# A change to a kernel

A Trainium2 kernel in raw Bass. Each change is traced through the code before it is run; then its result is given, and at the end why.

## The inputs

From the reference program:

~~~python
kernel_name = 'mk_seq_postln_d2_jaxref_r8_af3cf1'
~~~

The reference program's inputs, by name, type and shape:

~~~text
L0_attn_hidden_states: float32 [2, 1024, 128]
L0_attn_in_proj_w: float32 [512, 128]
L0_attn_conv_w: float32 [256, 4]
L0_attn_conv_b: float32 [256]
L0_attn_out_proj_w: float32 [128, 256]
L0_attn_log_dt: float32 [256]
L0_attn_A_re: float32 [256, 16]
L0_attn_A_im: float32 [256, 16]
L0_attn_C_re: float32 [256, 16]
L0_attn_C_im: float32 [256, 16]
L0_attn_D_skip: float32 [256]
L0_ffn_router_w: float32 [128, 64]
L0_ffn_router_b: float32 [64]
L0_ffn_w1: float32 [64, 128, 32]
L0_ffn_b1: float32 [64, 32]
L0_ffn_w2: float32 [64, 32, 128]
L0_ffn_b2: float32 [64, 128]
L0_ffn_sw1: float32 [2, 128, 256]
L0_ffn_sb1: float32 [2, 256]
L0_ffn_sw2: float32 [2, 256, 128]
L0_ffn_sb2: float32 [2, 128]
L1_attn_norm1_w: float32 [128]
L1_attn_norm2_w: float32 [128]
L1_attn_g_wq: float32 [128, 128]
L1_attn_g_kv_down: float32 [128, 32]
L1_attn_g_k_up: float32 [32, 32]
L1_attn_g_v_up: float32 [32, 32]
L1_attn_g_wo: float32 [128, 128]
L1_attn_l_wq: float32 [128, 128]
L1_attn_l_wk: float32 [128, 32]
L1_attn_l_wv: float32 [128, 32]
L1_attn_l_wo: float32 [128, 128]
L1_ffn_Wr: float32 [128, 8]
L1_ffn_br: float32 [8]
L1_ffn_W1: float32 [8, 128, 512]
L1_ffn_W2: float32 [8, 512, 128]
~~~

## The kernel

This version passes the check below. Parts that the changes do not touch are left out, as marked.

~~~python
import numpy as np
from contextlib import ExitStack
import concourse.bass as bass
from concourse import mybir
B, L, DM = 2, 1024, 128
T = B * L
CH = 512
NCH = T // CH
DIN, NST = 256, 16
MH = DIN // 128
Q = 32
NJ = L // Q
GC = 8
NG = MH * 32 // GC
E1, H1, ES, HS1 = 64, 32, 2, 256
KB1 = E1 * H1 // 128
KBS = ES * HS1 // 128
E2, FF2 = 8, 512
H, KVH, HD, LAT, WIN = 16, 4, 8, 32, 32
QL = 128 - WIN
NL = -(-L // QL)
LP = WIN + NL * QL
NQT = L // 128
NT = T // 128
EPS_LN, EPS_RMS = 1e-5, 1e-6
MAGIC = 12582912.0
TWO_PI = 6.283185
C1, C2 = 6.28125, 0.0019350051879882812
C3 = 2 * np.pi - C1 - C2
LOG2E, LN2H, LN2L = 1.4426950408889634, 0.693359375, -2.12194440e-4
K_Q31, K_MRE, K_MIM, K_LROW, K_JROW, K_SEL = 0, 1, 2, 3, 36, 68
K_MEAN, K_HEAD, K_DEN, K_ID, K_CAUS, K_BAND, K_N = 72, 200, 328, 456, 584, 712, 808
def constants():
# ... lines 34 to 64 left out
    first = np.tile(np.arange(E2, 0, -1, dtype=np.float32), (128, NT))
# ... lines 66 to 70 left out
def lay_out(x):
# ... lines 72 to 113 left out
    a["r2_b"] = np.tile(x["L1_ffn_br"], (128, 1))
# ... lines 115 to 118 left out
def spread(ap, axis, n):
    dims = [list(d) for d in ap.ap]
    return bass.AP(tensor=ap.tensor, offset=ap.offset, ap=dims[:axis] + [[0, n]] + dims[axis:])
def build(nc, dram, out, stages=99):
    f32, bf16, i32 = mybir.dt.float32, mybir.dt.bfloat16, mybir.dt.int32
    ALU, ACT, AX = mybir.AluOpType, mybir.ActivationFunctionType, mybir.AxisListType
    ADD, SUB, MUL = ALU.add, ALU.subtract, ALU.mult
    stack = ExitStack()
    def sem(name):
        return stack.enter_context(nc.semaphore(name))
    def sb(name, shape, dt=f32):
        return stack.enter_context(nc.sbuf_tensor(name, shape, dt))
    with stack:
        cst = sb("cst", [128, K_N])
        X = sb("X", [128, T])
        xn = sb("xn", [128, B, LP])
        work = sb("work", [128, 4 * T + 256])
        dev, sq, y0 = (work[:, n * T:(n + 1) * T] for n in range(3))
        arena = sb("arena", [128, 33000])
        wts = {name: sb("w_" + name, list(dram[name].shape)) for name in dram
               if name.split("_")[0] in ("r1", "m1", "norm", "g", "l", "r2", "sel2", "first")
               and name != "m1_w2"}
        two = [stack.enter_context(nc.psum_tensor(f"banks{i}", [128, 2, CH], f32)) for i in range(4)]
        two_banks = [two[0], two[1]]
        bank = [two[i // 2][:, i % 2, :] for i in range(8)]
        def place(at, *shape, dt=f32):
            n = int(np.prod(shape))
            words = n // (2 if dt == bf16 else 1)
            assert at + words <= 33000, (at, shape)
            v = arena[:, at:at + words]
            if dt != f32:
                v = v.bitcast(dt)
            names = "abcd"[:len(shape)]
            return v.rearrange(f"p ({' '.join(names)}) -> p {' '.join(names)}",
                               **{k: s for k, s in zip(names, shape)})
        def const(at, n, rows=128):
            return cst[0:rows, at:at + n]
        chain = {}
        def link(eng, ins):
            s = chain[eng.engine]
            s[1] += 1
            ins.then_inc(s[0], 1)
            eng.wait_ge(s[0], s[1])
# ... lines 162 to 171 left out
        normed = sem("normed")
        def tok(c):
            return slice(c * CH, (c + 1) * CH)
        def xn_tok(c):
            return xn[:, c // 2, WIN + c % 2 * CH:WIN + (c % 2 + 1) * CH]
        def pe_norm(pe, k, rms):
            if not rms:
                for c in range(NCH):
                    pe.wait_ge(resid_ready, NCH * resid_index[k] + c + 1)
                    pe.matmul(bank[c][:, :], const(K_MEAN, 128), X[:, tok(c)], start=True, stop=True)\
                        .then_inc(mean_ready, 1)
            for c in range(NCH):
                pe.wait_ge(square_ready, NCH * k + c + 1)
                pe.matmul(bank[4 + c][:, :], const(K_MEAN, 128), sq[:, tok(c)], start=True, stop=True)\
                    .then_inc(var_ready, 1)
        def act_norm(act, k, rms):
# ... lines 188 to 194 left out
                    act.wait_ge(dev_ready, ln_index[k] * NCH + c + 1)
                act.activation(sq[:, tok(c)], X[:, tok(c)] if rms else dev[:, tok(c)], ACT.Square)\
                    .then_inc(square_ready, 1)
            for c in range(NCH):
                act.wait_ge(var_ready, NCH * k + c + 1)
                link(act, act.activation(y0[:, tok(c)], bank[4 + c][:, :], ACT.Ln,
                                         bias=eps[:, rms:rms + 1]))
                act.activation(y0[:, tok(c)], y0[:, tok(c)], ACT.Exp, scale=-0.5).then_inc(guess_ready, 1)
        def rsqrt_step(dve, guess, square, tmp, eps_value):
            link(dve, dve.scalar_tensor_tensor(tmp, guess, -0.5, guess, MUL, MUL))
            link(dve, dve.scalar_tensor_tensor(tmp, square, eps_value, tmp, ADD, MUL))
            link(dve, dve.scalar_tensor_tensor(guess, tmp, 1.5, guess, ADD, MUL))
# ... lines 207 to 222 left out
        eps = sb("eps", [128, 2])
# ... lines 224 to 235 left out
        EU = place(at, 64, 32); at += 2048
        EV = place(at, 64, 32); at += 2048
        F1 = place(at, 64, Q + 1); at += 64 * (Q + 1)
        F2 = place(at, 64, Q + 1); at += 64 * (Q + 1)
        TP = place(at, 64, Q); at += 2048
# ... lines 241 to 255 left out
        kd = nc.dram_tensor("taps", (4, 64, 64), f32, kind="Internal").ap()
# ... lines 257 to 340 left out
        def lookup(act, n, dst, src, func, **kw):
            act.wait_ge(tables, n)
            act.activation(dst, src, func, **kw).then_inc(looked_up, 1)
# ... lines 344 to 376 left out
        def to_turns(dve, f, w, k):
            link(dve, dve.tensor_scalar(k, w, 1 / (2 * np.pi), MAGIC, MUL, ADD))
            link(dve, dve.tensor_scalar(k, k, MAGIC, None, SUB))
            for part in (C1, C2, C3):
                link(dve, dve.scalar_tensor_tensor(w, k, -part, w, MUL, ADD))
            return dve.tensor_scalar(f, w, 1 / (2 * np.pi), None, MUL)
        def wrap(dve, v, k):
            link(dve, dve.tensor_scalar(k, v, MAGIC, MAGIC, ADD, SUB))
            link(dve, dve.tensor_tensor(v, v, k, SUB))
# ... lines 386 to 426 left out
            def cmul(re, im, ar, ai, br, bi, conj):
                link(dve, dve.tensor_tensor(t1, ar, br, MUL))
                link(dve, dve.tensor_tensor(t2, ai, bi, MUL))
                link(dve, dve.tensor_tensor(re, t1, t2, ADD if conj else SUB))
                link(dve, dve.tensor_tensor(t1, ai, br, MUL))
                link(dve, dve.tensor_tensor(t2, ar, bi, MUL))
                link(dve, dve.tensor_tensor(im, t1, t2, SUB if conj else ADD))
# ... lines 434 to 479 left out
        def act_tables(act):
            a1, f1, v1 = (w[:, 0:1024].rearrange("p (c n) -> p c n", n=NST) for w in tmpw[:3])
            mag1, s1, h1 = (w[:, 1024:2048].rearrange("p (c n) -> p c n", n=NST) for w in tmpw[:3])
            lookup(act, 1, SN2, FR2, ACT.Sin, scale=TWO_PI)
            lookup(act, 1, SH2, FR2, ACT.Sin, scale=TWO_PI / 2)
            lookup(act, 3, s1, v1, ACT.Sin, scale=TWO_PI)
            lookup(act, 3, h1, v1, ACT.Sin, scale=TWO_PI / 2)
            lookup(act, 3, mag1, a1, ACT.Exp, scale=q31)
        def act_tables2(act):
            v2, m2, s2, h2 = (w.rearrange("p (c l) -> p c l", l=Q + 1) for w in tmpw)
            lookup(act, 6, m2, m2, ACT.Exp)
            lookup(act, 6, s2, v2, ACT.Sin, scale=TWO_PI)
            lookup(act, 6, h2, v2, ACT.Sin, scale=TWO_PI / 2)
            act.wait_ge(tables, 7)
            act.activation(cos_j, sin_j, ACT.Sin, scale=TWO_PI / 2).then_inc(looked_up, 1)
            act.wait_ge(looked_up, 9)
            act.activation(sin_j, sin_j, ACT.Sin, scale=TWO_PI).then_inc(looked_up, 1)
# ... lines 497 to 578 left out
        def sp_moe1(sp):
            names = [n for n in wts]
            for n in names:
                sp.dma_start(wts[n][:, :], dram[n]).then_inc(m1_in, 16)
            sp.wait_ge(y_ready, NG)
            sp.dma_start(m1_w2, dram["m1_w2"].rearrange("p (a b) -> p a b", b=128)).then_inc(late_in, 16)
            sp.dma_start(sel1_f, dram["sel1"].rearrange("p (a b) -> p a b", b=128)).then_inc(late_in, 16)
# ... lines 586 to 593 left out
            def turn(g):
                if g == 0:
                    pe.wait_ge(cw_ready, 1)
                if g >= 2:
                    pe.wait_ge(cwt_split, g - 1)
                for t in range(4 * g, 4 * g + 4):
                    ins = pe.transpose(bank[3 + g % 2][:, 128 * (t % 4):128 * (t % 4) + 128],
                                       cw2[:, t].rearrange("p a e -> p (a e)"), const(K_ID, 128))
                ins.then_inc(cwt_ready, 1)
# ... lines 603 to 708 left out
        q9 = [place(8448 * b, H, NL * QL, dt=bf16) for b in range(B)]
        k9 = [place(16896 + 2176 * b, KVH, LP, dt=bf16) for b in range(B)]
        vt = place(21248, B * NL, KVH, 32)
        rope = place(24064, 2, L + CH)
        parts = [place(27136 + 768 * n, 3, CH, dt=bf16) for n in range(3)]
        rot = [work[:, CH * n:CH * n + CH] for n in range(3)]
        rot2 = work[:, CH * 3:CH * 4]
        rsq = [work[:, CH * n:CH * n + CH] for n in (4, 5)]
        rgs = [work[:, CH * n:CH * n + CH] for n in (6, 7)]
        rtm = work[:, CH * 8:CH * 9]
        lat = work[0:LAT, CH * 12:CH * 16]
        probs = [work[:, 2 * CH * n:2 * CH * n + 2 * CH] for n in range(3)]
        osb = [work[:, CH * n:CH * n + CH] for n in (6, 7)]
        rec = work[:, CH * 8:CH * 9]
        onrm = [work[:, CH * n:CH * n + CH] for n in (9, 10)]
        q_dram = [nc.dram_tensor(f"q_parts{n}", (3, 128, T), bf16, kind="Internal").ap() for n in range(2)]
        k_dram = [nc.dram_tensor(f"k_parts{n}", (3, 32, T), bf16, kind="Internal").ap() for n in range(2)]
        lat_ready, lat_copied, v_ready, v_copied = (sem(n) for n in ("lat_ready", "lat_copied", "v_ready", "v_copied"))
        rope_in, pr_ready, rot_ready, rsq_ready, ms_ready, gs_ready, parts_ready = (
            sem(n) for n in ("rope_in", "pr_ready", "rot_ready", "rsq_ready", "ms_ready", "gs_ready", "parts_ready"))
        parts_out = [sem(f"parts_out{n}") for n in range(3)]
        in9 = [sem(f"relayout_in{b}") for b in range(B)]
        pads = sem("pads")
        x_in = place(30000, T)
        x_kept, x_added = sem("x_kept"), sem("x_added")
        def pool_attn(pool):
            for c in range(NCH):
                pool.wait_ge(normed, NCH + c + 1)
                pool.tensor_copy(x_in[:, tok(c)], X[:, tok(c)]).then_inc(x_kept, 1)
            for c in range(NCH):
                pool.wait_ge(x_kept, c + 1)
                pool.wait_ge(normed, NCH * 3 + c + 1)
                pool.tensor_tensor(X[:, tok(c)], X[:, tok(c)], x_in[:, tok(c)], ADD).then_inc(x_added, 1)
        scores_ready, exp_done, masked, pv_done = (sem(n) for n in ("scores_ready", "exp_done", "masked", "pv_done"))
        osb_ready, den_ready, on_ready, wo_ready, added = (
            sem(n) for n in ("osb_ready", "den_ready", "on_ready", "wo_ready", "added"))
        NIT = 1 + NCH
        sends = [KVH if i == 0 else 1 for i in range(NIT)] * 2
        slot_of = [j % 3 for j in range(2 * NIT)]
        def sent(j):
            return 16 * sum(sends[m] for m in range(j + 1) if slot_of[m] == slot_of[j])
        def item_banks(i):
            return [(4, 5), (2, 3), (0, 1), (2, 3), (0, 1)][i]
        def sp_attn(sp, n):
            if n == 0:
                sp.wait_ge(normed, 2 * NCH)
            else:
                sp.wait_ge(parts_ready, NIT)
            sp.dma_start(rope, dram["rope"][n]).then_inc(rope_in, 16)
            sp.wait_ge(pads, 1)
            for i in range(NIT):
                j = NIT * n + i
                sp.wait_ge(parts_ready, j + 1)
                p = parts[slot_of[j]]
                if i == 0:
# ... lines 764 to 766 left out
                else:
                    sp.dma_start(q_dram[n][:, :, tok(i - 1)].rearrange("a r t -> r a t"), p)\
                        .then_inc(parts_out[slot_of[j]], 16)
                if i in (2, 4):
                    b = i // 2 - 1
                    for m in range(NIT * n, j + 1):
                        sp.wait_ge(parts_out[slot_of[m]], sent(m))
                    if n == 1 and b == 0:
                        sp.wait_ge(pv_done, PG)
                    for a in range(3):
                        for c in range(3):
                            r = slice((3 * a + c) * HD, (3 * a + c) * HD + HD)
                            sp.dma_start(q9[b][r, :, 0:L], q_dram[n][c, :, L * b:L * b + L]
                                         .rearrange("(h d) t -> d h t", d=HD)).then_inc(in9[b], 16)
                            sp.dma_start(k9[b][r, :, WIN:WIN + L], k_dram[n][a, :, L * b:L * b + L]
                                         .rearrange("(h d) t -> d h t", d=HD)).then_inc(in9[b], 16)
        def v_tiles(n):
            return [(b, i) for b in range(B) for i in range(NL if n else NQT)]
        def pe_proj(pe, n):
# ... lines 786 to 800 left out
            def project(i):
                j = NIT * n + i
                b0, b1 = item_banks(i)
                if i == 2:
                    pe.wait_ge(v_copied, n + 1)
                if i >= 3:
                    pe.wait_ge(rot_ready, j - 1)
                if i == 0:
                    for w, bk in ((0, b0), (32, b1)):
                        for c in range(NCH):
                            x = lat[:, tok(c)] if n == 0 else xn_tok(c)
                            ins = pe.matmul(bank[bk][32 * c:32 * c + 32, :], kv[:, w:w + 32], x, start=True, stop=True)
                else:
                    for w, bk in ((0, b0), (128, b1)):
                        ins = pe.matmul(bank[bk][:, :], q[:, w:w + 128], xn_tok(i - 1), start=True, stop=True)
                ins.then_inc(pr_ready, 1)
            def mean_square(i):
                j = NIT * n + i
                pe.wait_ge(rsq_ready, j + 1)
                if i >= 2:
                    pe.wait_ge(parts_ready, j - 1)
                pe.matmul(bank[6 + i % 2][:, :], const(K_HEAD, 128), rsq[i % 2], start=True, stop=True)\
                    .then_inc(ms_ready, 1)
            project(0)
            project(1)
# ... lines 826 to 830 left out
        def act_proj(act, n):
            if n == 0:
                for c in range(NCH):
                    act.wait_ge(lat_ready, c + 1)
                    act.activation(lat[:, tok(c)], bank[c % 2][0:LAT, :], ACT.Copy).then_inc(lat_copied, 1)
            def squares(i):
                j = NIT * n + i
                act.wait_ge(rot_ready, j + 1)
                if i >= 2:
                    act.wait_ge(ms_ready, j - 1)
                act.activation(rsq[i % 2], rot[i % 3], ACT.Square).then_inc(rsq_ready, 1)
            squares(0)
            squares(1)
            for i in range(NIT):
                j = NIT * n + i
                act.wait_ge(ms_ready, j + 1)
                if i >= 2:
                    act.wait_ge(parts_ready, j - 1)
                link(act, act.activation(rgs[i % 2], bank[6 + i % 2][:, :], ACT.Ln, bias=eps[:, 1:2]))
                act.activation(rgs[i % 2], rgs[i % 2], ACT.Exp, scale=-0.5).then_inc(gs_ready, 1)
                if i + 2 < NIT:
                    squares(i + 2)
        def dve_proj(dve, n):
            if n == 0:
                for b in range(B):
                    dve.memset(k9[b][0:9 * HD, :, 0:WIN], 0.0)
                    dve.memset(k9[b][0:9 * HD, :, WIN + L:LP], 0.0)
                    ins = dve.memset(q9[b][0:9 * HD, :, L:NL * QL], 0.0)
                ins.then_inc(pads, 1)
            else:
                dve.wait_ge(pv_done, PG)
            link(dve, dve.memset(vt, 1.0))
            if n == 1:
                for b in range(B):
                    link(dve, dve.memset(vt[0:WIN, NL * b], 0.0))
            dve.wait_ge(v_ready, n + 1)
            nt = len(v_tiles(n))
            for t0 in range(0, nt, 16):
                m = min(16, nt - t0)
                ins = dve.tensor_copy(vt[:, t0:t0 + m, :, 0:HD], bank[t0 // 16][:, 0:32 * m]
                                      .rearrange("p (t k d) -> p t k d", k=KVH, d=HD))
            ins.then_inc(v_copied, 1)
            dve.wait_ge(rope_in, 16 * (n + 1))
            def rotate(i):
                j = NIT * n + i
                b0, b1 = item_banks(i)
                at = L if i == 0 else (i - 1) % 2 * CH
                dve.wait_ge(pr_ready, j + 1)
                if j >= 3:
                    dve.wait_ge(parts_ready, j - 2 if i >= 3 else NIT * n)
                r = rot[i % 3]
                link(dve, dve.tensor_tensor(r, bank[b0][:, :], rope[:, 0, at:at + CH], MUL))
                link(dve, dve.tensor_tensor(rot2, bank[b1][:, :], rope[:, 1, at:at + CH], MUL))
                dve.tensor_tensor(r, r, rot2, ADD).then_inc(rot_ready, 1)
            def finish(i):
                j = NIT * n + i
                r, p = rot[i % 3], parts[slot_of[j]]
                dve.wait_ge(gs_ready, j + 1)
                rsqrt_step(dve, rgs[i % 2], bank[6 + i % 2][:, :], rtm, EPS_RMS)
                link(dve, dve.tensor_tensor(r, r, rgs[i % 2], MUL))
                if j >= 3:
                    dve.wait_ge(parts_out[slot_of[j]], sent(j - 3))
                link(dve, dve.tensor_copy(p[:, 0], r))
                link(dve, dve.tensor_tensor(r, r, p[:, 0], SUB))
                link(dve, dve.tensor_copy(p[:, 1], r))
                dve.tensor_tensor(p[:, 2], r, p[:, 1], SUB).then_inc(parts_ready, 1)
            rotate(0)
            rotate(1)
            for i in range(NIT):
                if i + 2 < NIT:
                    rotate(i + 2)
                finish(i)
        def tiles(n):
            if n == 0:
                return [(b, t, t + 1) for b in range(B) for t in range(NQT)]
            return [(b, t, 1) for b in range(B) for t in range(NL)]
        def pairs(n):
            return [(o, kt, hp) for o, (b, t, nk) in enumerate(tiles(n)) for kt in range(nk) for hp in range(2)]
        PG, PL = len(pairs(0)), len(pairs(1))
        width = (128, QL)
        base_s, base_o = (0, PG), (0, len(tiles(0)))
        masks_before = (0, 2 * len(tiles(0)))
        def ends(n):
            last = {}
            for s, (o, _, _) in enumerate(pairs(n)):
                last[o] = s
            return {s: o for o, s in last.items()}
        D_COPY, D_DEN, D_OUTS = 2, 3, (9, 5)
        def wo_group(n, o):
            b, t, _ = tiles(n)[o]
            per = 4 if n == 0 else 5
            w = width[n]
            count = NQT if n == 0 else NL
            first = t // per * per
            full = t % per == per - 1 or t == count - 1
            g = sum(1 for m in range(o) if wo_full(n, m))
            return (t % per) * w, full, (L * b + first * w, min(L * b + (t + 1) * w, L * b + L)), g
        def wo_full(n, o):
            b, t, _ = tiles(n)[o]
            per = 4 if n == 0 else 5
            return t % per == per - 1 or t == (NQT if n == 0 else NL) - 1
        def pe_core(pe, n):
            P, E, TL, w = pairs(n), ends(n), tiles(n), width[n]
            wo = wts["g_o" if n == 0 else "l_o"]
            def scores(s):
                o, kt, hp = P[s]
                b, t, _ = TL[o]
                if hp == 0 and kt == 0 and t == 0:
                    pe.wait_ge(in9[b], 18 * 16 * (n + 1))
                if s == 0:
                    pe.wait_ge(parts_ready, NIT * (n + 1))
                if s >= 2:
                    pe.wait_ge(exp_done, base_s[n] + s - 1)
                for kv in (2 * hp, 2 * hp + 1):
                    k0 = WIN + 128 * kt if n == 0 else QL * t
                    out_ = bank[2 * (s % 2) + kv % 2][:, 0:4 * w].rearrange("p (h q) -> p h q", h=4)
                    ins = pe.matmul(out_, k9[b][0:9 * HD, kv, k0:k0 + 128],
                                    q9[b][0:9 * HD, 4 * kv:4 * kv + 4, w * t:w * t + w], start=True, stop=True)
                ins.then_inc(scores_ready, 1)
            def values(s):
                o, kt, hp = P[s]
                b, t, nk = TL[o]
                if kt == nk - 1:
                    pe.wait_ge(masked, masks_before[n] + 2 * o + hp + 1)
                else:
                    pe.wait_ge(exp_done, base_s[n] + s + 1)
                if kt == 0 and hp == 0 and o >= 2:
                    pe.wait_ge(osb_ready, base_o[n] + o - 1)
                tile = (NQT if n == 0 else NL) * b + (kt if n == 0 else t)
                for kv in (2 * hp, 2 * hp + 1):
                    ins = pe.matmul(bank[4 + o % 2][32 * kv:32 * kv + 32, 0:4 * w], vt[:, tile, kv, :],
                                    probs[s % 3][:, (kv % 2) * CH:(kv % 2) * CH + 4 * w],
                                    start=(kt == 0), stop=(kt == nk - 1))
                ins.then_inc(pv_done, 1)
            def denominators(o):
                pe.wait_ge(osb_ready, base_o[n] + o + 1)
                if o >= 1:
                    pe.wait_ge(on_ready, base_o[n] + o)
                pe.matmul(bank[6][:, 0:4 * w], const(K_DEN, 128), osb[o % 2][:, 0:4 * w], start=True, stop=True)\
                    .then_inc(den_ready, 1)
            def outputs(o):
                at, full, cols, g = wo_group(n, o)
                pe.wait_ge(on_ready, base_o[n] + o + 1)
                if at == 0 and g >= 1:
                    if n == 0:
                        pe.wait_ge(resid_ready, NCH * 2 + g)
                    elif (g - 1) % 3 == 0:
                        pe.wait_ge(added, (g - 1) // 3 + 1)
                    else:
                        pe.wait_ge(resid_ready, NCH * 3 + (g - 1) // 3 * 2 + (g - 1) % 3)
                for h in range(4):
                    ins = pe.matmul(bank[7][:, at:at + w], wo[:, 128 * h:128 * h + 128],
                                    onrm[o % 2][:, w * h:w * h + w], start=(h == 0), stop=(h == 3))
                ins.then_inc(wo_ready, 1)
            scores(0)
            scores(1)
            for s in range(len(P) + D_OUTS[n]):
                if s < len(P):
                    values(s)
                    if s + 2 < len(P):
                        scores(s + 2)
                if s - D_DEN in E:
                    denominators(E[s - D_DEN])
                if s - D_OUTS[n] in E:
                    outputs(E[s - D_OUTS[n]])
        def act_core(act, n):
            P, E, w = pairs(n), ends(n), width[n]
            for s in range(len(P) + D_COPY):
                if s < len(P):
                    act.wait_ge(scores_ready, base_s[n] + s + 1)
                    if s >= 3:
                        act.wait_ge(pv_done, base_s[n] + s - 2)
                    k = 2 * (s % 2)
                    p = probs[s % 3].rearrange("p (k c) -> p k c", k=2)[:, :, 0:4 * w]
                    act.activation(p, two_banks[s % 2][:, :, 0:4 * w], ACT.Exp, scale=HD ** -0.5)\
                        .then_inc(exp_done, 1)
                if s - D_COPY in E:
                    o = E[s - D_COPY]
                    act.wait_ge(pv_done, base_s[n] + s - D_COPY + 1)
                    if o >= 2:
                        act.wait_ge(on_ready, base_o[n] + o - 1)
                    act.activation(osb[o % 2][:, 0:4 * w], bank[4 + o % 2][:, 0:4 * w], ACT.Copy)\
                        .then_inc(osb_ready, 1)
        def dve_core(dve, n):
            P, E, TL, w = pairs(n), ends(n), tiles(n), width[n]
            mask = const(K_CAUS, 128) if n == 0 else const(K_BAND, QL)
            for s in range(len(P) + D_OUTS[n]):
                if s < len(P) and P[s][1] == TL[P[s][0]][2] - 1:
                    dve.wait_ge(exp_done, base_s[n] + s + 1)
                    for half in range(2):
                        v = probs[s % 3][:, half * CH:half * CH + 4 * w].rearrange("p (h q) -> p h q", h=4)
                        ins = dve.tensor_tensor(v, v, spread(mask, 1, 4), MUL)
                    ins.then_inc(masked, 1)
                if s - D_DEN in E:
                    o = E[s - D_DEN]
                    dve.wait_ge(den_ready, base_o[n] + o + 1)
                    if o >= 2:
                        dve.wait_ge(wo_ready, base_o[n] + o - 1)
                    link(dve, dve.reciprocal(rec[:, 0:4 * w], bank[6][:, 0:4 * w]))
                    dve.tensor_tensor(onrm[o % 2][:, 0:4 * w], osb[o % 2][:, 0:4 * w], rec[:, 0:4 * w], MUL)\
                        .then_inc(on_ready, 1)
                if s - D_OUTS[n] in E:
                    o = E[s - D_OUTS[n]]
                    at, full, (x0, x1), g = wo_group(n, o)
                    if full:
                        dve.wait_ge(wo_ready, base_o[n] + o + 1)
                        dve.wait_ge(x_kept if n == 0 else x_added, NCH)
                        ins = dve.tensor_tensor(X[:, x0:x1], X[:, x0:x1], bank[7][:, 0:x1 - x0], ADD)
                        ins.then_inc(resid_ready if n == 0 or g % 3 > 0 else added, 1)
# ... lines 1040 to 1056 left out
            sem(n) for n in ("mb_ready", "xe_ready", "up2_ready", "gelu_done", "down2", "m2_out", "pb_ready", "pb_copied"))
        KBE = FF2 // 128
        def sp_moe2(sp):
            sp.wait_ge(pv_done, PG + 2 * NL)
            sp.dma_start(m2_w1, dram["m2_w1"]).then_inc(m2_in, 16)
            sp.dma_start(m2_w2, dram["m2_w2"].rearrange("p (a b) -> p a b", b=128)).then_inc(m2_in, 16)
        def pe_moe2(pe):
            for t in range(NT):
                pe.wait_ge(normed, NCH * 4 + t // 4 + 1)
                ins = pe.matmul(bank[0][:, 8 * t:8 * t + 8], X[:, 128 * t:128 * t + 128], r2w[:, :],
                                start=True, stop=True)
            ins.then_inc(route2_ready, 1)
            pe.wait_ge(mk_ready, 1)
            for g in range(NCH):
                if g >= 2:
                    pe.wait_ge(mt_copied, g - 1)
                for t in range(4 * g, 4 * g + 4):
                    ins = pe.transpose(bank[1 + g % 2][0:16, 128 * (t % 4):128 * (t % 4) + 128], mk2[:, t], const(K_ID, 128))
                ins.then_inc(mt_ready, 1)
            pe.wait_ge(mt_copied, NCH)
            for c in range(NCH):
                if c >= 2:
                    pe.wait_ge(pb_copied, c - 1)
                pe.matmul(bank[1 + c % 2][:, :], sel2f[:, 128 * E2:128 * E2 + 128], mt[0:16, tok(c)],
                          start=True, stop=True).then_inc(pb_ready, 1)
            pe.wait_ge(pb_copied, NCH)
            pe.wait_ge(m2_in, 32)
            def masks(n):
                c, e = n // E2, n % E2
                if n >= 1:
                    pe.wait_ge(xe_ready, n)
                pe.matmul(bank[0][:, :], selb[0:16, e, :], mtb[0:16, tok(c)], start=True, stop=True)\
                    .then_inc(mb_ready, 1)
            def up(m):
                n, k = m // KBE, m % KBE
                e = n % E2
                pe.wait_ge(xe_ready, n + 1)
                if m >= 4:
                    pe.wait_ge(gelu_done, m - 3)
                pe.matmul(bank[1 + m % 4][:, :], m2_w1[:, FF2 * e + 128 * k:FF2 * e + 128 * k + 128], xe[n % 2],
                          start=True, stop=True).then_inc(up2_ready, 1)
            def down(m):
                n, k = m // KBE, m % KBE
                c, e = n // E2, n % E2
                if e == 0 and k == 0 and c >= 2:
                    pe.wait_ge(resid_ready, NCH * 4 + c - 1)
                pe.wait_ge(gelu_done, m + 1)
                ins = pe.matmul(bank[6 + c % 2][:, :], m2_w2[:, KBE * e + k, :], ge[m % 4],
                                start=(e == 0 and k == 0), stop=(e == E2 - 1 and k == KBE - 1))
                ins.then_inc(down2, 1)
            masks(0)
            masks(1)
            M = NCH * E2 * KBE
            up(0)
            up(1)
            up(2)
            for m in range(M):
                if m + 3 < M:
                    up(m + 3)
                if m % KBE == 0 and m // KBE + 2 < NCH * E2:
                    masks(m // KBE + 2)
                down(m)
        def act_moe2(act):
            act.wait_ge(sig_in, 1)
            act.activation(rt, rt, ACT.Sigmoid).then_inc(sig_out, 1)
            for m in range(NCH * E2 * KBE):
                act.wait_ge(up2_ready, m + 1)
                if m >= 4:
                    act.wait_ge(down2, m - 3)
                act.activation(ge[m % 4], bank[1 + m % 4][:, :], ACT.Gelu).then_inc(gelu_done, 1)
# ... lines 1127 to 1146 left out
            def result(c):
                dve.wait_ge(m2_out_at(c)[0], m2_out_at(c)[1])
                t = pbx[:, tok(c)]
                link(dve, dve.tensor_tensor(t, t, bank[6 + c % 2][:, :], MUL))
                dve.tensor_tensor(X[:, tok(c)], X[:, tok(c)], t, ADD).then_inc(resid_ready, 1)
# ... lines 1152 to 1160 left out
        def m2_out_at(c):
            return down2, KBE * E2 * (c + 1)
# ... lines 1163 to 1183 left out
        def _(pool):
            if stages >= 3:
                pool_attn(pool)
# ... lines 1187 to 1238 left out
def kernel(**inputs):
    from concourse import bacc
    from concourse.bass_utils import run_bass_kernel_spmd
    nc = bacc.Bacc("TRN2", target_bir_lowering=False, num_devices=1)
    arrays = {"in_" + k: v for k, v in lay_out({k: np.asarray(v) for k, v in inputs.items()}).items()}
    dram = {k[3:]: nc.dram_tensor(k, v.shape, mybir.dt.from_np(v.dtype), kind="ExternalInput").ap()
            for k, v in arrays.items()}
    out = nc.dram_tensor("out", (DM, T), mybir.dt.float32, kind="ExternalOutput").ap()
    build(nc, dram, out)
    r = run_bass_kernel_spmd(nc, [arrays], core_ids=[0])
    return np.ascontiguousarray(np.asarray(r.results[0]["out"]).T).reshape(B, L, DM)
~~~

## The check

Each version is built for the chip and then run in the instruction-level simulator with its race detector on. The run must end, and the outputs must be finite and agree with the reference within bounds. A version can fail by a data race, a semaphore race, a deadlock, NaN or inf, wrong values, a read of memory that it has not written, or a refusal by the build. The simulator fills memory that was never written with NaN and refuses most reads of bytes that still belong to an earlier tile.

## Change 1, to the kernel above

~~~diff
--- before.py
+++ after.py
@@ -27,6 +27,7 @@
 TWO_PI = 6.283185
 C1, C2 = 6.28125, 0.0019350051879882812
 C3 = 2 * np.pi - C1 - C2
+LOG_EXP = "natural_log_exp_and_others"
 LOG2E, LN2H, LN2L = 1.4426950408889634, 0.693359375, -2.12194440e-4
 K_Q31, K_MRE, K_MIM, K_LROW, K_JROW, K_SEL = 0, 1, 2, 3, 36, 68
 K_MEAN, K_HEAD, K_DEN, K_ID, K_CAUS, K_BAND, K_N = 72, 200, 328, 456, 584, 712, 808
@@ -139,7 +140,6 @@
                if name.split("_")[0] in ("r1", "m1", "norm", "g", "l", "r2", "sel2", "first")
                and name != "m1_w2"}
         two = [stack.enter_context(nc.psum_tensor(f"banks{i}", [128, 2, CH], f32)) for i in range(4)]
-        two_banks = [two[0], two[1]]
         bank = [two[i // 2][:, i % 2, :] for i in range(8)]
         def place(at, *shape, dt=f32):
             n = int(np.prod(shape))
@@ -195,6 +195,7 @@
                     act.wait_ge(dev_ready, ln_index[k] * NCH + c + 1)
                 act.activation(sq[:, tok(c)], X[:, tok(c)] if rms else dev[:, tok(c)], ACT.Square)\
                     .then_inc(square_ready, 1)
+            act.preload_act_table_set(LOG_EXP)
             for c in range(NCH):
                 act.wait_ge(var_ready, NCH * k + c + 1)
                 link(act, act.activation(y0[:, tok(c)], bank[4 + c][:, :], ACT.Ln,
@@ -711,16 +712,16 @@
         vt = place(21248, B * NL, KVH, 32)
         rope = place(24064, 2, L + CH)
         parts = [place(27136 + 768 * n, 3, CH, dt=bf16) for n in range(3)]
-        rot = [work[:, CH * n:CH * n + CH] for n in range(3)]
-        rot2 = work[:, CH * 3:CH * 4]
-        rsq = [work[:, CH * n:CH * n + CH] for n in (4, 5)]
-        rgs = [work[:, CH * n:CH * n + CH] for n in (6, 7)]
-        rtm = work[:, CH * 8:CH * 9]
+        rot = [work[:, CH * n:CH * n + CH] for n in range(5)]
+        rot2, rtm = work[:, CH * 5:CH * 6], work[:, CH * 6:CH * 7]
+        rsq = [work[:, CH * n:CH * n + CH] for n in (7, 8)]
+        rgs = [work[:, CH * n:CH * n + CH] for n in (9, 10)]
         lat = work[0:LAT, CH * 12:CH * 16]
-        probs = [work[:, 2 * CH * n:2 * CH * n + 2 * CH] for n in range(3)]
-        osb = [work[:, CH * n:CH * n + CH] for n in (6, 7)]
-        rec = work[:, CH * 8:CH * 9]
-        onrm = [work[:, CH * n:CH * n + CH] for n in (9, 10)]
+        RING = 6
+        probs = [work[:, 2 * CH * n:2 * CH * n + 2 * CH] for n in range(RING)]
+        osb = [work[:, CH * n:CH * n + CH] for n in (12, 13)]
+        onrm = [work[:, CH * n:CH * n + CH] for n in (14, 15)]
+        rec, rec2 = place(29440, CH), place(27136, CH)
         q_dram = [nc.dram_tensor(f"q_parts{n}", (3, 128, T), bf16, kind="Internal").ap() for n in range(2)]
         k_dram = [nc.dram_tensor(f"k_parts{n}", (3, 32, T), bf16, kind="Internal").ap() for n in range(2)]
         lat_ready, lat_copied, v_ready, v_copied = (sem(n) for n in ("lat_ready", "lat_copied", "v_ready", "v_copied"))
@@ -729,17 +730,40 @@
         parts_out = [sem(f"parts_out{n}") for n in range(3)]
         in9 = [sem(f"relayout_in{b}") for b in range(B)]
         pads = sem("pads")
+        normed9, high_ready, rest_ready, mid_ready = (
+            sem(n) for n in ("item_normed", "high_ready", "rest_ready", "mid_ready"))
         x_in = place(30000, T)
         x_kept, x_added = sem("x_kept"), sem("x_added")
         def pool_attn(pool):
-            for c in range(NCH):
-                pool.wait_ge(normed, NCH + c + 1)
+            pool.wait_ge(normed, 2 * NCH)
+            for b in range(B):
+                link(pool, pool.memset(arena[64:128, 8448 * b:8448 * b + 8448], 0.0))
+                link(pool, pool.memset(arena[64:128, 16896 + 2176 * b:16896 + 2176 * b + 2176], 0.0))
+                pool.memset(k9[b][0:64, :, 0:WIN], 0.0)
+                pool.memset(k9[b][0:64, :, WIN + L:LP], 0.0)
+                pool.memset(q9[b][0:64, :, L:NL * QL], 0.0).then_inc(pads, 1)
+                pool.wait_ge(pads, b + 1)
+            for c in range(NCH):
                 pool.tensor_copy(x_in[:, tok(c)], X[:, tok(c)]).then_inc(x_kept, 1)
+            pool_parts(pool, 0)
             for c in range(NCH):
                 pool.wait_ge(x_kept, c + 1)
                 pool.wait_ge(normed, NCH * 3 + c + 1)
                 pool.tensor_tensor(X[:, tok(c)], X[:, tok(c)], x_in[:, tok(c)], ADD).then_inc(x_added, 1)
-        scores_ready, exp_done, masked, pv_done = (sem(n) for n in ("scores_ready", "exp_done", "masked", "pv_done"))
+            pool_parts(pool, 1)
+        def pool_parts(pool, n):
+            for i in range(NIT + 1):
+                if i < NIT:
+                    j = NIT * n + i
+                    pool.wait_ge(high_ready, j + 1)
+                    pool.tensor_tensor(rot[i], rot[i], parts[slot_of[j]][:, 0], SUB).then_inc(rest_ready, 1)
+                if i >= 1:
+                    j = NIT * n + i - 1
+                    pool.wait_ge(mid_ready, j + 1)
+                    pool.tensor_tensor(parts[slot_of[j]][:, 2], rot[i - 1], parts[slot_of[j]][:, 1], SUB)\
+                        .then_inc(parts_ready, 1)
+        scores_ready, exp_done, masked, pv_done, guessed = (
+            sem(n) for n in ("scores_ready", "exp_done", "masked", "pv_done", "den_guessed"))
         osb_ready, den_ready, on_ready, wo_ready, added = (
             sem(n) for n in ("osb_ready", "den_ready", "on_ready", "wo_ready", "added"))
         NIT = 1 + NCH
@@ -755,7 +779,6 @@
             else:
                 sp.wait_ge(parts_ready, NIT)
             sp.dma_start(rope, dram["rope"][n]).then_inc(rope_in, 16)
-            sp.wait_ge(pads, 1)
             for i in range(NIT):
                 j = NIT * n + i
                 sp.wait_ge(parts_ready, j + 1)
@@ -771,8 +794,9 @@
                     b = i // 2 - 1
                     for m in range(NIT * n, j + 1):
                         sp.wait_ge(parts_out[slot_of[m]], sent(m))
+                    sp.wait_ge(pads, b + 1)
                     if n == 1 and b == 0:
-                        sp.wait_ge(pv_done, PG)
+                        sp.wait_ge(pv_done, UG)
                     for a in range(3):
                         for c in range(3):
                             r = slice((3 * a + c) * HD, (3 * a + c) * HD + HD)
@@ -818,7 +842,7 @@
                 j = NIT * n + i
                 pe.wait_ge(rsq_ready, j + 1)
                 if i >= 2:
-                    pe.wait_ge(parts_ready, j - 1)
+                    pe.wait_ge(normed9, j - 1)
                 pe.matmul(bank[6 + i % 2][:, :], const(K_HEAD, 128), rsq[i % 2], start=True, stop=True)\
                     .then_inc(ms_ready, 1)
             project(0)
@@ -838,27 +862,32 @@
                 act.wait_ge(rot_ready, j + 1)
                 if i >= 2:
                     act.wait_ge(ms_ready, j - 1)
-                act.activation(rsq[i % 2], rot[i % 3], ACT.Square).then_inc(rsq_ready, 1)
+                act.activation(rsq[i % 2], rot[i], ACT.Square).then_inc(rsq_ready, 1)
+            def part(i, m):
+                j = NIT * n + i
+                act.wait_ge((normed9, rest_ready)[m], j + 1)
+                if m == 0 and j >= 3:
+                    act.wait_ge(parts_out[slot_of[j]], sent(j - 3))
+                act.activation(parts[slot_of[j]][:, m], rot[i], ACT.Copy).then_inc((high_ready, mid_ready)[m], 1)
             squares(0)
             squares(1)
-            for i in range(NIT):
-                j = NIT * n + i
-                act.wait_ge(ms_ready, j + 1)
-                if i >= 2:
-                    act.wait_ge(parts_ready, j - 1)
-                link(act, act.activation(rgs[i % 2], bank[6 + i % 2][:, :], ACT.Ln, bias=eps[:, 1:2]))
-                act.activation(rgs[i % 2], rgs[i % 2], ACT.Exp, scale=-0.5).then_inc(gs_ready, 1)
+            for i in range(NIT + 2):
+                if i < NIT:
+                    j = NIT * n + i
+                    act.wait_ge(ms_ready, j + 1)
+                    if i >= 2:
+                        act.wait_ge(normed9, j - 1)
+                    link(act, act.activation(rgs[i % 2], bank[6 + i % 2][:, :], ACT.Ln, bias=eps[:, 1:2]))
+                    act.activation(rgs[i % 2], rgs[i % 2], ACT.Exp, scale=-0.5).then_inc(gs_ready, 1)
                 if i + 2 < NIT:
                     squares(i + 2)
+                if 1 <= i <= NIT:
+                    part(i - 1, 0)
+                if i >= 2:
+                    part(i - 2, 1)
         def dve_proj(dve, n):
-            if n == 0:
-                for b in range(B):
-                    dve.memset(k9[b][0:9 * HD, :, 0:WIN], 0.0)
-                    dve.memset(k9[b][0:9 * HD, :, WIN + L:LP], 0.0)
-                    ins = dve.memset(q9[b][0:9 * HD, :, L:NL * QL], 0.0)
-                ins.then_inc(pads, 1)
-            else:
-                dve.wait_ge(pv_done, PG)
+            if n == 1:
+                dve.wait_ge(pv_done, UG)
             link(dve, dve.memset(vt, 1.0))
             if n == 1:
                 for b in range(B):
@@ -876,24 +905,18 @@
                 b0, b1 = item_banks(i)
                 at = L if i == 0 else (i - 1) % 2 * CH
                 dve.wait_ge(pr_ready, j + 1)
-                if j >= 3:
-                    dve.wait_ge(parts_ready, j - 2 if i >= 3 else NIT * n)
-                r = rot[i % 3]
+                if n:
+                    dve.wait_ge(parts_ready, NIT)
+                r = rot[i]
                 link(dve, dve.tensor_tensor(r, bank[b0][:, :], rope[:, 0, at:at + CH], MUL))
                 link(dve, dve.tensor_tensor(rot2, bank[b1][:, :], rope[:, 1, at:at + CH], MUL))
                 dve.tensor_tensor(r, r, rot2, ADD).then_inc(rot_ready, 1)
             def finish(i):
                 j = NIT * n + i
-                r, p = rot[i % 3], parts[slot_of[j]]
+                r = rot[i]
                 dve.wait_ge(gs_ready, j + 1)
                 rsqrt_step(dve, rgs[i % 2], bank[6 + i % 2][:, :], rtm, EPS_RMS)
-                link(dve, dve.tensor_tensor(r, r, rgs[i % 2], MUL))
-                if j >= 3:
-                    dve.wait_ge(parts_out[slot_of[j]], sent(j - 3))
-                link(dve, dve.tensor_copy(p[:, 0], r))
-                link(dve, dve.tensor_tensor(r, r, p[:, 0], SUB))
-                link(dve, dve.tensor_copy(p[:, 1], r))
-                dve.tensor_tensor(p[:, 2], r, p[:, 1], SUB).then_inc(parts_ready, 1)
+                dve.tensor_tensor(r, r, rgs[i % 2], MUL).then_inc(normed9, 1)
             rotate(0)
             rotate(1)
             for i in range(NIT):
@@ -904,18 +927,14 @@
             if n == 0:
                 return [(b, t, t + 1) for b in range(B) for t in range(NQT)]
             return [(b, t, 1) for b in range(B) for t in range(NL)]
-        def pairs(n):
-            return [(o, kt, hp) for o, (b, t, nk) in enumerate(tiles(n)) for kt in range(nk) for hp in range(2)]
-        PG, PL = len(pairs(0)), len(pairs(1))
+        def units(n):
+            return [(o, kt) for o, (b, t, nk) in enumerate(tiles(n)) for kt in range(nk)]
+        UG, UL = len(units(0)), len(units(1))
         width = (128, QL)
-        base_s, base_o = (0, PG), (0, len(tiles(0)))
-        masks_before = (0, 2 * len(tiles(0)))
+        base_u, base_o = (0, UG), (0, len(tiles(0)))
         def ends(n):
-            last = {}
-            for s, (o, _, _) in enumerate(pairs(n)):
-                last[o] = s
-            return {s: o for o, s in last.items()}
-        D_COPY, D_DEN, D_OUTS = 2, 3, (9, 5)
+            return {u: o for u, (o, kt) in enumerate(units(n)) if kt == tiles(n)[o][2] - 1}
+        D_COPY, D_DEN, D_GUESS, D_NORM, D_OUT = 2, 3, 4, (3, 4), (6, 6)
         def wo_group(n, o):
             b, t, _ = tiles(n)[o]
             per = 4 if n == 0 else 5
@@ -930,37 +949,37 @@
             per = 4 if n == 0 else 5
             return t % per == per - 1 or t == (NQT if n == 0 else NL) - 1
         def pe_core(pe, n):
-            P, E, TL, w = pairs(n), ends(n), tiles(n), width[n]
+            U, E, TL, w = units(n), ends(n), tiles(n), width[n]
             wo = wts["g_o" if n == 0 else "l_o"]
-            def scores(s):
-                o, kt, hp = P[s]
+            def scores(u, hp):
+                o, kt = U[u]
                 b, t, _ = TL[o]
                 if hp == 0 and kt == 0 and t == 0:
                     pe.wait_ge(in9[b], 18 * 16 * (n + 1))
-                if s == 0:
+                if u == 0:
                     pe.wait_ge(parts_ready, NIT * (n + 1))
-                if s >= 2:
-                    pe.wait_ge(exp_done, base_s[n] + s - 1)
+                else:
+                    pe.wait_ge(exp_done, 2 * (base_u[n] + u) + hp - 1)
+                k0 = WIN + 128 * kt if n == 0 else QL * t
                 for kv in (2 * hp, 2 * hp + 1):
-                    k0 = WIN + 128 * kt if n == 0 else QL * t
-                    out_ = bank[2 * (s % 2) + kv % 2][:, 0:4 * w].rearrange("p (h q) -> p h q", h=4)
-                    ins = pe.matmul(out_, k9[b][0:9 * HD, kv, k0:k0 + 128],
-                                    q9[b][0:9 * HD, 4 * kv:4 * kv + 4, w * t:w * t + w], start=True, stop=True)
+                    out_ = bank[kv][:, 0:4 * w].rearrange("p (h q) -> p h q", h=4)
+                    ins = pe.matmul(out_, k9[b][:, kv, k0:k0 + 128],
+                                    q9[b][:, 4 * kv:4 * kv + 4, w * t:w * t + w], start=True, stop=True)
                 ins.then_inc(scores_ready, 1)
-            def values(s):
-                o, kt, hp = P[s]
+            def values(u):
+                o, kt = U[u]
                 b, t, nk = TL[o]
                 if kt == nk - 1:
-                    pe.wait_ge(masked, masks_before[n] + 2 * o + hp + 1)
+                    pe.wait_ge(masked, 2 * (base_o[n] + o + 1))
                 else:
-                    pe.wait_ge(exp_done, base_s[n] + s + 1)
-                if kt == 0 and hp == 0 and o >= 2:
+                    pe.wait_ge(exp_done, 2 * (base_u[n] + u + 1))
+                if kt == 0 and o >= 2:
                     pe.wait_ge(osb_ready, base_o[n] + o - 1)
                 tile = (NQT if n == 0 else NL) * b + (kt if n == 0 else t)
-                for kv in (2 * hp, 2 * hp + 1):
+                for kv in range(KVH):
+                    p = probs[(2 * u + kv // 2) % RING]
                     ins = pe.matmul(bank[4 + o % 2][32 * kv:32 * kv + 32, 0:4 * w], vt[:, tile, kv, :],
-                                    probs[s % 3][:, (kv % 2) * CH:(kv % 2) * CH + 4 * w],
-                                    start=(kt == 0), stop=(kt == nk - 1))
+                                    p[:, kv % 2 * CH:kv % 2 * CH + 4 * w], start=(kt == 0), stop=(kt == nk - 1))
                 ins.then_inc(pv_done, 1)
             def denominators(o):
                 pe.wait_ge(osb_ready, base_o[n] + o + 1)
@@ -982,55 +1001,71 @@
                     ins = pe.matmul(bank[7][:, at:at + w], wo[:, 128 * h:128 * h + 128],
                                     onrm[o % 2][:, w * h:w * h + w], start=(h == 0), stop=(h == 3))
                 ins.then_inc(wo_ready, 1)
-            scores(0)
-            scores(1)
-            for s in range(len(P) + D_OUTS[n]):
-                if s < len(P):
-                    values(s)
-                    if s + 2 < len(P):
-                        scores(s + 2)
-                if s - D_DEN in E:
-                    denominators(E[s - D_DEN])
-                if s - D_OUTS[n] in E:
-                    outputs(E[s - D_OUTS[n]])
+            scores(0, 0)
+            scores(0, 1)
+            for u in range(len(U) + D_OUT[n]):
+                if u + 1 < len(U):
+                    scores(u + 1, 0)
+                if 1 <= u <= len(U):
+                    values(u - 1)
+                if u + 1 < len(U):
+                    scores(u + 1, 1)
+                if u - D_DEN in E:
+                    denominators(E[u - D_DEN])
+                if u - D_OUT[n] in E:
+                    outputs(E[u - D_OUT[n]])
         def act_core(act, n):
-            P, E, w = pairs(n), ends(n), width[n]
-            for s in range(len(P) + D_COPY):
-                if s < len(P):
-                    act.wait_ge(scores_ready, base_s[n] + s + 1)
-                    if s >= 3:
-                        act.wait_ge(pv_done, base_s[n] + s - 2)
-                    k = 2 * (s % 2)
-                    p = probs[s % 3].rearrange("p (k c) -> p k c", k=2)[:, :, 0:4 * w]
-                    act.activation(p, two_banks[s % 2][:, :, 0:4 * w], ACT.Exp, scale=HD ** -0.5)\
-                        .then_inc(exp_done, 1)
-                if s - D_COPY in E:
-                    o = E[s - D_COPY]
-                    act.wait_ge(pv_done, base_s[n] + s - D_COPY + 1)
+            U, E, w = units(n), ends(n), width[n]
+            for u in range(len(U) + D_GUESS):
+                for hp in range(2 if u < len(U) else 0):
+                    s = 2 * u + hp
+                    act.wait_ge(scores_ready, 2 * base_u[n] + s + 1)
+                    if s >= RING:
+                        act.wait_ge(pv_done, base_u[n] + (s - RING) // 2 + 1)
+                    p = probs[s % RING].rearrange("p (k c) -> p k c", k=2)[:, :, 0:4 * w]
+                    act.activation(p, two[hp][:, :, 0:4 * w], ACT.Exp, scale=HD ** -0.5).then_inc(exp_done, 1)
+                if n == 1 and u - D_GUESS in E:
+                    o = E[u - D_GUESS]
+                    act.wait_ge(den_ready, base_o[n] + o + 1)
+                    if o >= 1:
+                        act.wait_ge(on_ready, base_o[n] + o)
+                    link(act, act.activation(rec[:, 0:4 * w], bank[6][:, 0:4 * w], ACT.Ln))
+                    act.activation(rec[:, 0:4 * w], rec[:, 0:4 * w], ACT.Exp, scale=-1.0).then_inc(guessed, 1)
+                if u - D_COPY in E:
+                    o = E[u - D_COPY]
+                    act.wait_ge(pv_done, base_u[n] + u - D_COPY + 1)
                     if o >= 2:
                         act.wait_ge(on_ready, base_o[n] + o - 1)
                     act.activation(osb[o % 2][:, 0:4 * w], bank[4 + o % 2][:, 0:4 * w], ACT.Copy)\
                         .then_inc(osb_ready, 1)
         def dve_core(dve, n):
-            P, E, TL, w = pairs(n), ends(n), tiles(n), width[n]
-            mask = const(K_CAUS, 128) if n == 0 else const(K_BAND, QL)
-            for s in range(len(P) + D_OUTS[n]):
-                if s < len(P) and P[s][1] == TL[P[s][0]][2] - 1:
-                    dve.wait_ge(exp_done, base_s[n] + s + 1)
-                    for half in range(2):
-                        v = probs[s % 3][:, half * CH:half * CH + 4 * w].rearrange("p (h q) -> p h q", h=4)
-                        ins = dve.tensor_tensor(v, v, spread(mask, 1, 4), MUL)
-                    ins.then_inc(masked, 1)
-                if s - D_DEN in E:
-                    o = E[s - D_DEN]
-                    dve.wait_ge(den_ready, base_o[n] + o + 1)
+            U, E, TL, w = units(n), ends(n), tiles(n), width[n]
+            mask = spread(spread(const(K_CAUS, 128) if n == 0 else const(K_BAND, QL), 1, 4), 1, 2)
+            for u in range(len(U) + D_OUT[n]):
+                if u < len(U) and u in E:
+                    for hp in range(2):
+                        s = 2 * u + hp
+                        dve.wait_ge(exp_done, 2 * base_u[n] + s + 1)
+                        v = probs[s % RING].rearrange("p (k c) -> p k c", k=2)[:, :, 0:4 * w]\
+                            .rearrange("p k (h q) -> p k h q", h=4)
+                        dve.tensor_tensor(v, v, mask, MUL).then_inc(masked, 1)
+                if u - D_NORM[n] in E:
+                    o = E[u - D_NORM[n]]
+                    d, r, r2 = bank[6][:, 0:4 * w], rec[:, 0:4 * w], rec2[:, 0:4 * w]
+                    if n == 0:
+                        dve.wait_ge(den_ready, base_o[n] + o + 1)
+                        link(dve, dve.reciprocal(r, d))
+                    else:
+                        dve.wait_ge(guessed, o + 1)
+                        link(dve, dve.tensor_tensor(r2, d, r, MUL))
+                        link(dve, dve.scalar_tensor_tensor(r2, r2, 2.0, r, SUB, MUL))
                     if o >= 2:
                         dve.wait_ge(wo_ready, base_o[n] + o - 1)
-                    link(dve, dve.reciprocal(rec[:, 0:4 * w], bank[6][:, 0:4 * w]))
-                    dve.tensor_tensor(onrm[o % 2][:, 0:4 * w], osb[o % 2][:, 0:4 * w], rec[:, 0:4 * w], MUL)\
+                    dve.scalar_tensor_tensor(onrm[o % 2][:, 0:4 * w], osb[o % 2][:, 0:4 * w],
+                                             1.0 if n == 0 else -1.0, r if n == 0 else r2, MUL, MUL)\
                         .then_inc(on_ready, 1)
-                if s - D_OUTS[n] in E:
-                    o = E[s - D_OUTS[n]]
+                if u - D_OUT[n] in E:
+                    o = E[u - D_OUT[n]]
                     at, full, (x0, x1), g = wo_group(n, o)
                     if full:
                         dve.wait_ge(wo_ready, base_o[n] + o + 1)
@@ -1057,7 +1092,7 @@
             sem(n) for n in ("mb_ready", "xe_ready", "up2_ready", "gelu_done", "down2", "m2_out", "pb_ready", "pb_copied"))
         KBE = FF2 // 128
         def sp_moe2(sp):
-            sp.wait_ge(pv_done, PG + 2 * NL)
+            sp.wait_ge(pv_done, UG + NL)
             sp.dma_start(m2_w1, dram["m2_w1"]).then_inc(m2_in, 16)
             sp.dma_start(m2_w2, dram["m2_w2"].rearrange("p (a b) -> p a b", b=128)).then_inc(m2_in, 16)
         def pe_moe2(pe):
~~~

### Trace

1. Hunks in order.
- A name `LOG_EXP` is added, and `two_banks` goes (`two[hp]` replaces it).
- `act_norm` gains `act.preload_act_table_set(LOG_EXP)`.
- The `work` layout changes: five `rot`, moved `rot2/rtm/rsq/rgs`, six `probs`, `osb` at 12 and 13, `onrm` at 14 and 15. `rec` and `rec2` go into the arena.
- The Pool takes over the pads (now 128 rows of `q9/k9`) and two of the split steps, with `high_ready`, `rest_ready`, `mid_ready` and `normed9`.
- SP waits on `pads` per b and on `pv_done` UG.
- `mean_square`, `act_proj` and `dve_proj` are rewired.
- The attention core goes from pairs to units, with new delays `D_GUESS`, `D_NORM`, `D_OUT` and the ACT guess for n=1.
- `sp_moe2` waits on UG + NL.

2. Space. `parts` end at 27136 + 3·768 = 29440. `rec` is 29440..29952 and `x_in` starts at 30000, so those are disjoint. `rec2` is 27136..27648, inside `parts[0]` (27136..27904); it returns in step 7. In `work`, `probs` take 0..6144, `osb/onrm` 6144..8192. They overlay `rot`, `rgs` and `lat`. `scores(0,0)` waits `parts_ready, NIT * (n + 1)`, which comes after every use of the item buffers, and the lat matmuls precede it on the PE.

3. Pads. With `k9[b][:, kv, ...]` the contraction reads 128 rows. Are rows 72 to 127 written? `pool.memset(arena[64:128, 8448 * b:8448 * b + 8448], 0.0)` and its k9 twin zero them, and the DMAs then fill rows up to 71. SP has `sp.wait_ge(pads, b + 1)` before those DMAs, and the PE waits on `in9[b]`. The pads in rows 0 to 63 are three memsets with the increment on the last; each Q7 core takes its own partitions in order and completion joins all eight cores. No unwritten row reaches the matmul. For n=1, `pv_done, UG` (72 units) covers the old reads.

4. Item pipeline. DVE order is rot0, rot1, rot2, fin0, rot3, fin1, rot4, fin2. ACT at i=0 does gs0 and squares(2); at i=1 gs1, squares(3), part(0,0); at i=2 gs2, squares(4), part(1,0), part(0,1). Pool takes high 1, then high 2, then mid 1, then high 3. Each is met by an earlier ACT step: mid 1 comes from part(0,1) at i=2, high 3 from part(2,0) at i=3. part(3,0) at i=4 waits `sent(0)`, sent after Pool's first `parts_ready`. No cycle. Reuse of bank 6+i%2 and `rgs` is held by `normed9, j - 1`, incremented by the last op of `finish`.

5. Core, n=0. Scores of (1,0) wait exp_done 1, and of (1,1) wait 2, which free banks 0,1 and 2,3. Exp s=6 waits pv_done 1, so unit 0 has released probs[0]. `masked` rises by 2 per tile, matching `2 * (base_o[n] + o + 1)`. Ends e are 0,2,5,9,14,20,27,35,36,38,41 and on. `denominators(o)` waits norms 0..o-1; the norm of o waits outputs 0..o-2. So outputs(o-2), at PE trip e(o-2)+6, must be issued before denominators(o+1), at trip e(o+1)+3. That needs e(o+1) − e(o-2) > 3. The smallest gap, at the seam, is 41 − 35 = 6. For n=0 the order holds.

6. Core, n=1. Every tile has one unit, so e(o) = o and the gap is exactly 3. Which comes first within the shared trip? By hand, with base_o = 16:
- PE u=3: `denominators(0)`. DVE u=4: norm(0), on_ready 17.
- PE u=4: `denominators(1)` waits on_ready 17. Norm(1) gives 18.
- PE u=5: `denominators(2)` waits on_ready 18; den_ready lets ACT guess at u=6 and `guessed` reach 3.
- DVE u=6: norm(2) has `o >= 2`, so `dve.wait_ge(wo_ready, base_o[n] + o - 1)` waits 17. The n=0 tiles gave 16, so `outputs(0)` of n=1 is needed.
- PE u=6: the code tests `if u - D_DEN in E` first. E[3] = 3, and `denominators(3)` executes `pe.wait_ge(on_ready, base_o[n] + o)`, that is 19, the increment of norm(2). Only after that comes `if u - D_OUT[n] in E`, E[0] = 0, `outputs(0)`.

So PE waits for norm(2), and norm(2) waits for an instruction behind that wait on the PE queue. Does another engine raise either semaphore? `on_ready` is incremented only in `dve_core` and `wo_ready` only in `outputs`, so no. Before the change the n=1 ends lay two pairs apart, with delays 3 and 5: outputs(0) came at pair 1+5 = 6 and denominators(3) at 7+3 = 10, so the cycle did not exist. The PE stops at u=6 on every schedule.

7. `rec2` against `parts[0]`. Item j=9 (n=1, i=4) uses slot 0. SP issues its DMA after parts_ready 10, the same count that lets the PE begin. The first tiles wait only `in9[0]`, whose DMAs were issued at i=2; the wait on `sent(9)` gates only `in9[1]`, needed at b=1. The DVE write of `rec2` in norm(0) is thus not ordered behind that DMA's read by any printed wait. This is an unordered access, though the short DMA may well be over before four units of work have passed. SP's middle lines for i == 0 are left out and concern another item.

8. Remaining places. The ACT guess writes `rec` after `on_ready` of the previous tile. The sign works out: (d·r − 2)·r times −1.0 is one Newton step. `scalar_tensor_tensor` takes one PSUM tensor at most. Whether the builder accepts `preload_act_table_set` with that name is not settled by any line; the Trainium skill (ScalarE: Activation LUTs) does say that such a set holds both exp and ln. `sp_moe2` waits 72 + 11 = 83, the global units and the local ones of b = 0.

9. Weighing. The wait cycle in step 6 is closed on every schedule: PE at denominators(3), DVE at norm(2), third tile of the local attention. The overlap in step 7 is touched a little earlier but depends on how the DMA's completion is seen. The forecast is that the run hangs in the second attention layer, with a reported race on `parts[0]`/`rec2` as the second possibility.

Verdict before the run: it deadlocks (chance of passing: 3 in 100).

### Result

The version failed with a data race.

~~~text
RaceCondition: Single-core race (core 0)
WRITE(arena) without proper synchronization with prior op READ(arena) that updates parts_out0 to 112, but this WRITE only waited on parts_out0 >= 96. The prior op is SDMA packets on HWDGE queue of SP (qSPDynamicHW) engines 0,1,2,3,4,5,6,7,8,9,10,11,12,13,14,15 (#130 on engine 0).
Prior Instruction I-212 :  SP DMACopy wait:S[parts_ready]>=10 out=[dt.bfloat16@q_parts1_set+1536:[[2048, 128], [262144, 3], [1, 512]]] in=[dt.bfloat16@arena_set+54272:[[66000, 128], [512, 3], [1, 512]]] queue=qSPDynamicHW mode=Copy oob_is_err=True cce_op=AluOpType.bypass single_packet=False ant_dge_precooked=True  update:S[parts_out0]+=16
Current Instruction I-7676 : DVE TensorTensor wait:S[den_guessed]>=1 out=[dt.float32@arena_set+27136:[[33000, 128], [1, 384]]] in=[dt.float32@banks3_set:[[1024, 128], [1, 384]], dt.float32@arena_set+29440:[[33000, 128], [1, 384]]] op=AluOpType.mult  update:S[vector_step]++1
~~~

## Trying a fix

Step 7 found this race: I-212 is the item-9 DMA, which raises `parts_out0` to 112. I-7676 is the first `rec2` write at 27136; its path had waited only for 96. The repair needs the DVE to wait for `sent(9)`. Step 6's hidden wait cycle needs `outputs(0)` before `denominators(3)`.

~~~diff
--- before.py
+++ after.py
@@ -935,5 +935,5 @@
         def ends(n):
             return {u: o for u, (o, kt) in enumerate(units(n)) if kt == tiles(n)[o][2] - 1}
-        D_COPY, D_DEN, D_GUESS, D_NORM, D_OUT = 2, 3, 4, (3, 4), (6, 6)
+        D_COPY, D_DEN, D_GUESS, D_NORM, D_OUT = 2, 3, 4, (3, 4), (6, 5)
         def wo_group(n, o):
             b, t, _ = tiles(n)[o]
@@ -1058,4 +1058,5 @@
                     else:
                         dve.wait_ge(guessed, o + 1)
+                        dve.wait_ge(parts_out[0], sent(2 * NIT - 1))
                         link(dve, dve.tensor_tensor(r2, d, r, MUL))
                         link(dve, dve.scalar_tensor_tensor(r2, r2, 2.0, r, SUB, MUL))
~~~

`sent(9)` is 16·7 = 112, the full count of slot 0, and its DMA waits on nothing in the core. With delay 5, `outputs(0)` runs at trip 5 behind norm(0) of trip 4, so norm(2) and `denominators(3)` can both proceed at trip 6; ACT's guess still precedes its copy. The remaining risk is an overlay of `rec` or `rec2` by later arena buffers on left-out lines, since the expert weights load from `pv_done` 83 onward. Chance of passing: 83 in 100.

The patched version passed the check.

The patched version passed, and it was not run on a chip. The wait orders every `rec2` write behind the last read of `parts[0]`; its repeats after the first tile add nothing. `D_OUT` 5 gives up one trip of distance before `outputs`. Neither hunk was tested alone, so the hang is shown by the code only. The forecast's "waits on nothing in the core" is too wide: SP passes `sp.wait_ge(pv_done, UG)` first, which the global core meets. The worry about later overlays rested on left-out lines.

## Why change 1 failed

The deciding rule comes from the message: a compute engine's write must be ordered after an earlier DMA's read of those bytes; here its waits, own or inherited, reached only 96 on `parts_out0` and not that DMA's full completion count, 112. The original kernel had no `rec2`, and its `rec` lay in `work`, away from `parts`.

The second rule comes from the code: an instruction that frees a wait must not stand on the same queue behind one that needs that wait's result.

A result on a chip can be harmed: the Trainium skill (DMA: Bandwidth & Descriptors) makes the full completion increment the ordering an author has. Overwritten bytes would go into `q_dram[1]`. How often timing would expose it was not run.

The trace in hindsight. Step 7 found the exact overlap and the missing wait, but softened it with "the short DMA may well be over". Step 9 then ranked it second because it "depends on how the DMA's completion is seen". A detector that follows waits does not need the transfer to be late: the count that was waited for falls short on every schedule. The trace's own trips also place norm(0) at u=4, before the PE stop at u=6.

Step 6 appears right by the code. The failing run stopped at the race and did not show this hang. The patched version does not have it, since its shorter delay issues `outputs(0)` one trip ahead of `denominators(3)`.

To carry over. When a new scratch tile is laid over a buffer that a DMA still reads, compute the last completion count and check that the writer's own or inherited waits reach it. To forecast which fault the check reports, rank an unordered pair that is reached early above a certain deadlock that is reached later; both must be mended.
